# A change to a kernel

A Trainium2 kernel in raw Bass. Each change is traced through the code before it is run; then its result is given, and at the end why.

## The inputs

From the reference program:

~~~python
kernel_name = 'mk_vit_tower_d4_tok_img1024_r4_005dec'
~~~

The reference program's inputs, by name, type and shape:

~~~text
x: float32 [4, 512, 256, 4]
L0_tok_weight: float32 [256, 4]
L0_tok_weighted_sum: float32 [256, 256]
L0_attn_Wq: float32 [256, 256]
L0_attn_bq: float32 [256]
L0_attn_Wk: float32 [256, 256]
L0_attn_bk: float32 [256]
L0_attn_Wv: float32 [256, 256]
L0_attn_bv: float32 [256]
L0_attn_Wo: float32 [256, 256]
L0_attn_bo: float32 [256]
L0_attn_Wks: float32 [256]
L0_attn_bks: float32 []
L0_ffn_w_gate: float32 [768, 256]
L0_ffn_w_up: float32 [768, 256]
L0_ffn_w_down: float32 [256, 768]
L1_attn_wq: float32 [256, 256]
L1_attn_bq: float32 [256]
L1_attn_wk: float32 [256, 256]
L1_attn_bk: float32 [256]
L1_attn_wv: float32 [256, 256]
L1_attn_bv: float32 [256]
L1_attn_wo: float32 [256, 256]
L1_attn_bo: float32 [256]
L1_attn_gamma: float32 [256]
L1_attn_beta: float32 [256]
L1_attn_pe: float32 [1, 1250, 256]
L1_ffn_sim_matrix: float32 [256, 16]
L1_ffn_gates: float32 [16]
L1_ffn_q_proj: float32 [16, 256, 64]
L1_ffn_k_proj: float32 [16, 256, 64]
L1_ffn_v_proj: float32 [16, 256, 64]
L1_ffn_o_proj: float32 [16, 64, 256]
L2_attn_W_spin: float32 [256, 256]
L2_attn_b_spin: float32 [256]
L2_attn_W_global: float32 [256, 256]
L2_attn_W_J: float32 [256, 256]
L2_attn_beta: float32 [1]
L2_ffn_w_gate: float32 [704, 256]
L2_ffn_w_up: float32 [704, 256]
L2_ffn_w_down: float32 [256, 704]
L3_attn_qkv_w: float32 [256, 768]
L3_attn_qkv_b: float32 [768]
L3_attn_out_w: float32 [256, 256]
L3_attn_out_b: float32 [256]
L3_attn_g_attn: float32 [256]
L3_attn_b_attn: float32 [256]
L3_attn_g1: float32 [256]
L3_attn_b1: float32 [256]
L3_attn_g2: float32 [256]
L3_attn_b2: float32 [256]
L3_attn_w_ctx: float32 [256, 256]
L3_attn_w_x: float32 [256, 256]
L3_attn_b_inl: float32 [256]
L3_attn_ff_w1: float32 [256, 1024]
L3_attn_ff_b1: float32 [1024]
L3_attn_ff_w2: float32 [1024, 256]
L3_attn_ff_b2: float32 [256]
L3_ffn_attn_mask: bool [1024, 1024]
L3_ffn_Wg: float32 [256, 16]
L3_ffn_Wq: float32 [16, 256, 64]
L3_ffn_bq: float32 [16, 64]
L3_ffn_Wkv: float32 [16, 256, 128]
L3_ffn_bkv: float32 [16, 128]
L3_ffn_Wo: float32 [16, 64, 256]
L3_ffn_bo: float32 [256]
L3_ffn_ln_g: float32 [256]
L3_ffn_ln_b: float32 [256]
~~~

## The kernel

This version passes the check below. Parts that the changes do not touch are left out, as marked.

~~~python
from contextlib import ExitStack, contextmanager
import numpy as np
import concourse.bass as bass
import concourse.mybir as mybir
F32 = mybir.dt.float32
BF16 = mybir.dt.bfloat16
U32 = mybir.dt.uint32
I16 = mybir.dt.int16
U16 = mybir.dt.uint16
ALU = mybir.AluOpType
ACT = mybir.ActivationFunctionType
AX = mybir.AxisListType
ds = bass.ds
P = 128
B, T, C = 4, 512, 256
N = B * T
NT = N // P
CT = C // P
TPB = T // P
H, D = 16, 16
GH = 4
NG = H // GH
# ... lines 23 to 43 left out
def stage(k, name, sems, buffers=(), psum=()):
    nc = k.nc
    mine = {x: nc.alloc_semaphore(f"{name}_{x}") for x in sems}
# ... lines 47 to 50 left out
        s.ps = ctx.enter_context(nc.psum_tensor(f"{name}_ps", [P, 8, 512], F32))
        s.block = ctx.enter_context(nc.Block())
# ... lines 53 to 76 left out
def copy_rows(ap, n):
    return ap.rearrange("p (a b) -> p a b", b=n)
class ConstantMaker:
# ... lines 80 to 118 left out
    def vector(self, dve):
# ... lines 120 to 122 left out
        nc.vector.tensor_copy(c.identb[:, :], c.ident[:, :]).then_inc(s["c_col"], 1)
# ... lines 124 to 135 left out
def token_mixer(k, c, h, w0, w1):
    nc = k.nc
    KT = 4 * CT
    with stage(k, "tok", ["w", "wb", "wk", "x0", "x1", "xj1", "xj2", "xj3", "x_free", "y", "y_free"]
# ... lines 140 to 145 left out
        first = [s["x0"], s["xj1"], s["xj2"], s["xj3"]]
# ... lines 147 to 149 left out
        def _(sp):
            k.load(sp, copy_rows(s["ws"][:, :], C), "tok_wsT", s["w"], "(a p) o -> p a o", p=P)
            k.load(sp, s["wd"][0:1, :], "tok_wT", s["w"])
            for b in range(B):
# ... lines 154 to 157 left out
                else:
                    for j in range(TPB):
                        sp.dma_start(copy_rows(xs[0][:, :], T)[:, :, j * P:(j + 1) * P],
                                     xT[:, :, j * P:(j + 1) * P]).then_inc(first[j], 16)
# ... lines 162 to 166 left out
        def _(pool):
            clear_retired(k, pool)
            pool.wait_ge(s["w"], 32)
            nc.gpsimd.partition_broadcast(s["wd"][:, :], s["wd"][0:1, :], P).then_inc(s["wb"], 1)
            pool.wait_ge(s["wb"], 1)
            maker.gpsimd(pool)
        @s.block.vector
        def _(dve):
            dve.wait_ge(s["wb"], 1)
# ... lines 176 to 183 left out
        def _(pe):
            pe.wait_ge(s["wk"], KT)
            for b in range(B):
                if b:
                    pe.wait_ge(xsem[b % 2], 16 * (b // 2 + 1))
                for j in range(TPB):
                    if b == 0:
                        pe.wait_ge(first[j], 16)
# ... lines 192 to 201 left out
        def _(act):
            for t in range(NT):
# ... lines 204 to 206 left out
                nc.scalar.copy(h[:, t * C:(t + 1) * C], s.ps[:, t % 4, 0:C]).then_inc(s["y_free"], 1)
# ... lines 208 to 211 left out
CORE_STEPS = B * NG
# ... lines 213 to 215 left out
def attention_slots(sparse, tri):
    row, col = {}, {}
# ... lines 218 to 220 left out
        col[key] = len(col)
# ... lines 222 to 241 left out
        for kt in range(TPB):
# ... lines 243 to 248 left out
    for rho in range(LEAD):
        for j in range(GH):
            max_tile(rho, j)
    q("shift", 0)
    for n in range(CORE_STEPS):
        b, g = n // NG, n % NG
        for kt in range(TPB):
            per_bank = heads_per_bank(T - kt * P if tri else T)
            for j in range(GH):
# ... lines 258 to 260 left out
            if kt == 2 and n + 1 < CORE_STEPS:
# ... lines 262 to 266 left out
            if g == 1 and b + 1 < B and sparse:
                if kt < 2:
                    r("cnt", b + 1, kt)
                else:
                    q("mask", b + 1, 2 * kt - 4)
                    q("mask", b + 1, 2 * kt - 3)
            if n == CORE_STEPS - 1 and kt == 1:
# ... lines 274 to 289 left out
            if g == 3 and b + 2 < B:
                if kt < 3:
                    r("qk", b + 2, kt + 1)
                elif sparse:
                    r("key", b + 2)
    r("back", CORE_STEPS - 1)
# ... lines 296 to 299 left out
def attention(k, c, name, h, src, pre, w, out_mode, mask, x=None, ctx_out=None, more=None, load_here=False, then=None):
    nc = k.nc
    R = 16 * PARTS
    G4 = TPB * C
    sparse, causal = mask == "sparse", mask == "causal"
    tri = sparse or causal
    row, col = attention_slots(sparse, tri)
# ... lines 307 to 313 stand in the diff
            ("lob", 4 * T, BF16), ("v", 2 * G4, F32), ("att", 2 * G4, F32), ("afb", 4 * C, F32),
            ("qs", NG * GH * T, BF16), ("ks_", NG * GH * T, BF16), ("pt", 2 * GH * T, F32), ("selb", GH, BF16),
            ("nmf", 2 * NT, F32), ("mtb", 2 * TPB * 32, BF16), ("mrow", 2 * T, BF16),
            ("vsb", 2 * TPB * GH * 32, F32), ("osb", T, F32), ("rden", TPB * GH, F32)]
    if pre != "pe":
        bufs += [("xnb", G4, F32)]
    if twice:
        bufs += [("var2", NT, F32), ("rsv2", NT, F32)]
    if then is not None:
# ... lines 323 to 329 stand in the diff
        ks = [s["ks_"][:, i * G:(i + 1) * G] for i in range(NG)]
        pt = [s["pt"][:, i * G:(i + 1) * G] for i in range(2)]
        nm = [s["nmf"][:, i * NT:(i + 1) * NT] for i in range(2)]
        mt = [s["mtb"][:, i * TPB * 32:(i + 1) * TPB * 32] for i in range(2)]
        mrow = [s["mrow"][:, i * T:(i + 1) * T] for i in range(2)]
        VW = TPB * GH * 32
        vs = [s["vsb"][:, i * VW:(i + 1) * VW] for i in range(2)]
# ... lines 337 to 340 left out
        hi, mid, lo = ([s[n][:, i * T:(i + 1) * T] for i in range(4)] for n in ("hib", "midb", "lob"))
        ld, wr = [s["ld0"], s["ld1"], s["ld2"], s["ld3"]], [s["wr0"], s["wr1"], s["wr2"], s["wr3"]]
        res = h if out_mode == "h" else x
        if sparse:
            maskb = [s["maskb"][:, i * TPB * T:(i + 1) * TPB * T] for i in range(2)]
            maskt = [s["maskt"][:, i * TPB * T:(i + 1) * TPB * T] for i in range(2)]
        def normed(b):
            return x[:, b * G4:(b + 1) * G4] if pre == "pe" else s["xnb"][:, :]
# ... lines 349 to 358 left out
        def exp_slot(n, kt, j):
            return col["exp", n, kt, j // per_bank(kt)]
        def max_width(t):
            return (t + 1) * P if tri else T
        class Step:
            def __init__(self, n):
                self.n, self.b, self.g, self.par, self.bp = n, n // NG, n % NG, n % 2, n // NG % 2
        def step(n):
            return Step(n) if 0 <= n < CORE_STEPS else None
        @s.block.sync
        def _(sp):
# ... lines 370 to 372 left out
            def load(x):
# ... lines 374 to 376 left out
                for slot, (a_, b_) in enumerate(slots):
                    for dst, q, m in ((qs, 0, a_), (ks, 1, b_)):
                        part = scratch[x.b, m, q, x.g * GH * D:(x.g + 1) * GH * D]
                        sp.dma_start(copy_rows(dst[x.g][D * slot:D * slot + D, :], T),
                                     part.rearrange("(h d) n -> d h n", d=D)).then_inc(ld[x.g], 16)
            def store(b, m):
                u = 4 * b + m
                for n, buf, sem in ((0, hi, s["hi"]), (1, mid, s["mid"]), (2, lo, s["lo"])):
# ... lines 385 to 394 left out
            for n in range(CORE_STEPS):
                x_ = Step(n)
                if n + 3 < CORE_STEPS:
                    if n:
                        sp.wait_ge(s["st"], exp_slot(n - 1, TPB - 1, GH - 1) + 1)
# ... lines 400 to 408 left out
        def _(pe):
# ... lines 410 to 413 left out
            def col_slot(u):
                if u >= 3:
                    pe.wait_ge(s["ex"], u - 2)
                return col_bank(u)
            def x_transposes(b, a):
                if a == 0:
                    pe.wait_ge(s["xn"], b + 1)
# ... lines 421 to 427 left out
            def qk(b, m):
                if m == 0:
                    pe.wait_ge(s["ex"], col["x", b, 1] + 1)
# ... lines 431 to 461 left out
            def mask_transposes(b, kt):
# ... lines 463 to 465 left out
                for q in range(kt, TPB):
                    mm = nc.tensor.matmul(s.ps[:, bank, q * P:(q + 1) * P],
                                          maskb[b % 2][:, q * T + kt * P:q * T + (kt + 1) * P], c.identb[:, :],
# ... lines 469 to 479 left out
            def output(b, i):
                pe.wait_ge(s["ex"], col["att", b, i] + 1)
# ... lines 482 to 488 left out
            def last_transposes(a):
                pe.wait_ge(s["mx"], row["back", CORE_STEPS - 3 + 2 * a] + 1)
# ... lines 491 to 495 left out
            def last_output(a):
                if a == 0:
                    pe.wait_ge(s["mx"], last_rows + 1)
                pe.wait_ge(s["ex"], col["att", B - 1, a] + 1)
# ... lines 500 to 507 left out
            def rows(x, t, j):
                W = max_width(t)
                per_slot = min(GH, 2 * heads_per_bank(W))
                u = row["max", x.n, t, j // per_slot]
                first = row_slot(u) if j % per_slot == 0 else row_bank(u)
                bank = first + j % per_slot // heads_per_bank(W)
                o = j % heads_per_bank(W) * W
                fold = sparse and t == 0
                mm = nc.tensor.matmul(s.ps[:, bank, o:o + W], qs[x.g][0:R, j * T + t * P:j * T + (t + 1) * P],
                                      ks[x.g][0:R, j * T:j * T + W], start=True, stop=not causal and not fold)
                if causal:
                    mm = nc.tensor.matmul(s.ps[:, bank, o + t * P:o + W], c.identb[:, :], c.causal[:, :], start=False,
                                          stop=True)
                if fold:
                    mm = nc.tensor.matmul(s.ps[:, bank, o:o + P], c.fold[:, :], c.lnm[:, 0:P], start=False, stop=True)
                if (j + 1) % per_slot == 0:
                    mm.then_inc(s["sc"], 1)
            def columns(x, kt, j):
                q0 = kt * P if tri else 0
                W = T - q0
# ... lines 528 to 540 stand in the diff
                q0 = kt * P if tri else 0
                if kt == 0:
                    pe.wait_ge(s["vs"], x.n + 1)
                    if x.n:
# ... lines 545 to 550 stand in the diff
                                          vs[x.par][:, (kt * GH + j) * 32:(kt * GH + j + 1) * 32],
                                          pt[kt % 2][:, j * T + q0:(j + 1) * T], start=kt == 0, stop=kt == TPB - 1)
                mm.then_inc(s["ov"], 1)
            def maxima_to_rows(x):
                pe.wait_ge(s["nmd"], x.n + 1)
                bank = col_slot(col["shift", x.n])
                for t in range(TPB):
                    mm = nc.tensor.matmul(s.ps[96:P, bank, t * P:(t + 1) * P], mt[x.par][:, t * 32:(t + 1) * 32],
                                          c.identb[:, :], start=True, stop=True)
                mm.then_inc(s["st"], 1)
            def back_to_tokens(x):
                pe.wait_ge(s["of"], x.n + 1)
# ... lines 563 to 567 left out
            def between_tiles(x, kt):
# ... lines 569 to 571 left out
                if g == 1 and b + 1 < B and sparse:
# ... lines 573 to 591 left out
                if g == 3 and b + 2 < B and kt == 3 and sparse:
                    key_row(b + 2)
            def rows_ahead(n, kt, j):
                x, t = step((TPB * n + kt + LEAD) // TPB), (kt + LEAD) % TPB
                if x is not None:
# ... lines 597 to 602 left out
            pe.wait_ge(s["wq"], 2 + CT * sparse)
            for m in range(4):
                qk(0, m)
            if sparse:
# ... lines 607 to 625 left out
            for n in range(CORE_STEPS):
                before, x_, after = step(n - 1), Step(n), step(n + 1)
# ... lines 628 to 652 left out
        def _(dve):
            ch = Chain(dve, s["dve"])
            mv = s["mv"]
            def stats(first, last):
# ... lines 657 to 661 left out
                one.then_inc(s["var"], 1)
            def deviations(first, last, n):
                dve.wait_ge(s["sd"], n + 1)
                at = slice(first, last)
                ch.link(nc.vector.reciprocal(s["rsv"][:, at], s["sdv"][:, at]))
                if twice:
                    one = mv[:, 2 * first:2 * last].rearrange("p (t s) -> p t s", s=2)[:, :, 1]
                    ch.link(nc.vector.tensor_tensor(s["var2"][:, at], one, s["rsv"][:, at], ALU.mult))
                    nc.vector.tensor_tensor(s["var2"][:, at], s["var2"][:, at], s["rsv"][:, at], ALU.mult
                                            ).then_inc(s["v2"], 1)
            def second_deviations(first, last, n):
                if twice:
                    at = slice(first, last)
                    dve.wait_ge(s["sd2"], n + 1)
                    ch.link(nc.vector.reciprocal(s["rsv2"][:, at], s["var2"][:, at]))
            def normalise_tile(b, j):
                t = TPB * b + j
                to = x[:, t * C:(t + 1) * C] if twice else normed(b)[:, j * C:(j + 1) * C]
# ... lines 680 to 685 left out
            def normalise_end(b, one):
# ... lines 687 to 693 left out
                one.then_inc(s["xn"], 1)
# ... lines 695 to 697 left out
            def qk_rest(b, m):
                bank = wait_slot(row["qk", b, m])
                u = 4 * b + m
                dve.wait_ge(s["hi"], u + 1)
                if u >= 4:
                    dve.wait_ge(s["lo"], u - 3)
                nc.vector.scalar_tensor_tensor(rest[u % 4], s.ps[:, bank, :], w.bqk[:, m:m + 1], hi[u % 4], ALU.add,
                                               ALU.subtract).then_inc(s["mx"], 1)
            def qk_low(b, m):
                u = 4 * b + m
                dve.wait_ge(s["mid"], u + 1)
                dve.wait_ge(s["mx"], row["qk", b, m] + 1)
                nc.vector.tensor_tensor(lo[u % 4], rest[u % 4], mid[u % 4], ALU.subtract).then_inc(s["lo"], 1)
# ... lines 711 to 723 left out
            def comparison(b, j):
# ... lines 725 to 729 left out
                ch.link(nc.vector.tensor_tensor_reduce(s["junk"][:, :], s["ksr"][:, j * P:(j + 1) * P], c.ident[:, :],
                                                       1.0, 0.0, ALU.mult, ALU.add, cols[:, j:j + 1]))
                ch.link(nc.vector.scalar_tensor_tensor(s["eq"][:, :], s["ksr"][:, :], cols[:, j:j + 1],
                                                       c.before[:, j * T:(j + 1) * T], ALU.is_equal, ALU.mult))
                nc.vector.scalar_tensor_tensor(s["gb"][:, j * T:(j + 1) * T], s["ksr"][:, :], cols[:, j:j + 1],
                                               s["eq"][:, :], ALU.is_lt, ALU.add).then_inc(s["g"], 1)
                dve.wait_ge(s["g"], TPB * b + j + 1)
            def mask_pair(b, a):
                bank = wait_slot(row["cnt", b, a])
                to = maskb[b % 2][:, 2 * a * T:2 * (a + 1) * T]
                one = nc.vector.tensor_scalar(copy_rows(to, T), s.ps[:, bank:bank + 2, :], 63.5, NEG, ALU.is_ge,
                                              ALU.mult)
                if a == 0:
                    ch.link(one)
                    first = maskb[b % 2][0:64, 0:P]
                    one = nc.vector.tensor_tensor(first, first, c.lnlo[0:64, :], ALU.add)
                one.then_inc(s["mx"], 1)
            def output(b, i):
# ... lines 748 to 751 left out
                dve.wait_ge(s["pre"], 2 * b + i + 1)
# ... lines 753 to 755 left out
                to = out_part(res, b, i)
                nc.vector.tensor_tensor(to, to, s.ps[:, bank, :], ALU.add).then_inc(s["mx"], 1)
            def output_stats(b, j):
# ... lines 759 to 765 left out
                nc.vector.tensor_reduce(s["top"][:, t:t + 1], part, AX.X, ALU.max)
                one = nc.vector.tensor_reduce(s["bottom"][:, t:t + 1], part, AX.X, ALU.min)
                if j == TPB - 1:
# ... lines 769 to 771 left out
                    one.then_inc(s["hb"], 1)
            def output_extremes():
                mean = then.mv[:, :].rearrange("p (t s) -> p t s", s=2)[:, :, 0]
                dve.wait_ge(s["hb"], B)
                ch.mark(nc.vector.tensor_tensor(s["top"][:, :], s["top"][:, :], mean, ALU.subtract))
                ch.link(nc.vector.tensor_tensor(s["bottom"][:, :], mean, s["bottom"][:, :], ALU.subtract))
                ch.link(nc.vector.tensor_tensor(s["top"][:, :], s["top"][:, :], s["bottom"][:, :], ALU.max))
                dve.wait_ge(s["hsd"], 1)
                ch.link(nc.vector.reciprocal(then.rsv[:, :], s["hstt"][:, 0:NT]))
                ch.link(nc.vector.tensor_tensor(s["top"][:, :], s["top"][:, :], then.rsv[:, :], ALU.mult))
                nc.vector.tensor_reduce(s["most"][:, :], s["top"][:, :], AX.X, ALU.max).then_inc(s["hm"], 1)
            def maxima(x, t, part):
# ... lines 784 to 787 left out
                first = GH * t + n_ * part
# ... lines 789 to 803 left out
                nc.vector.tensor_reduce(nm[x.par][:, first:first + n_], scores, AX.X, ALU.max).then_inc(s["mx"], 1)
# ... lines 805 to 861 left out
            dve.wait_ge(s["wb"], w.spreads)
# ... lines 863 to 870 left out
            nc.vector.tensor_scalar(w.bqk[:, 0:2], w.bqk[:, 0:2], 0.25, None, ALU.mult).then_inc(s["wq"], 1)
            wq = copy_rows(w.wqk[:, :], 2 * C)[:, :, 0:C]
            nc.vector.tensor_scalar(wq, wq, 0.25, None, ALU.mult).then_inc(s["wq"], 1)
            if sparse:
                for i in range(CT):
                    nc.vector.tensor_copy(w.wks[:, i * P:(i + 1) * P],
                                          w.wksc[:, i:i + 1].to_broadcast([P, P])).then_inc(s["wq"], 1)
            stats(TPB, NT)
            deviations(TPB, NT, 1)
            dve.wait_ge(s["wq"], 2 + CT * sparse)
            if pre != "pe" and not twice:
# ... lines 882 to 897 left out
            if sparse:
# ... lines 899 to 901 left out
            if sparse:
# ... lines 903 to 905 left out
                mask_pair(0, 1)
            for m in range(4):
                qk_rest(1, m)
                if m:
                    qk_low(1, m - 1)
            qk_low(1, 3)
            if sparse:
                key_row(1)
            dve.wait_ge(s["zero"], 1)
            def maxima_ahead(n, kt, part):
                x, t = step((TPB * n + kt + LEAD) // TPB), (kt + LEAD) % TPB
                if x is None or part and heads_per_bank(max_width(t)) > 1:
                    return
                maxima(x, t, part)
            def split_ahead(n, kt):
                x, t = step((TPB * n + kt + LEAD) // TPB), (kt + LEAD) % TPB
                if x is not None and t == TPB - 1:
                    split(x)
            for rho in range(LEAD):
                maxima_ahead(0, rho - LEAD, 0)
                maxima_ahead(0, rho - LEAD, 1)
                split_ahead(0, rho - LEAD)
            for n in range(CORE_STEPS):
                before, x_ = step(n - 1), Step(n)
                for kt in range(TPB):
                    maxima_ahead(n, kt, 0)
                    amid_tile(x_, kt)
                    maxima_ahead(n, kt, 1)
                    split_ahead(n, kt)
                    if kt == 2 and before is not None:
                        back_to_tokens(before)
                    between_tiles(x_, kt)
            back_to_tokens(Step(CORE_STEPS - 1))
            for i in range(2):
                output(B - 1, i)
                if then is not None:
                    output_stats(B - 1, 2 * i)
                    output_stats(B - 1, 2 * i + 1)
            if then is not None:
                output_extremes()
        @s.block.scalar
        def _(act):
# ... lines 948 to 950 left out
            def deviation(first, last):
                nc.scalar.activation(s["sdv"][:, first:last],
                                     s["mv"][:, 2 * first:2 * last].rearrange("p (t s) -> p t s", s=2)[:, :, 1],
                                     ACT.Sqrt, bias=c.eps[:, 0:1]).then_inc(s["sd"], 1)
            def second_deviation(first, last, n):
                if twice:
                    act.wait_ge(s["v2"], n + 1)
                    nc.scalar.activation(s["var2"][:, first:last], s["var2"][:, first:last], ACT.Sqrt, bias=c.eps[:, 0:1]
                                         ).then_inc(s["sd2"], 1)
            def x_copy(b, a):
                bank = wait_slot(col["x", b, a])
                nc.scalar.copy(copy_rows(xf, T)[:, :, a * 256:(a + 1) * 256], copy_rows(s.ps[:, bank, :], 256)
                               ).then_inc(s["ex"], 1)
            def qk_high(b, m):
# ... lines 965 to 967 left out
                    act.wait_ge(wr[u % 4], 48 * (u // 4))
                nc.scalar.activation(hi[u % 4], s.ps[:, row_bank(row["qk", b, m]), :], ACT.Identity,
                                     bias=w.bqk[:, m:m + 1]).then_inc(s["hi"], 1)
            def qk_mid(b, m):
                u = 4 * b + m
                act.wait_ge(s["mx"], row["qk", b, m] + 1)
# ... lines 974 to 981 stand in the diff
            def rows_out(x):
                bank = wait_slot(col["shift", x.n])
                if x.n >= 2:
                    act.wait_ge(s["rp"], x.n - 1)
                nc.scalar.copy(mrow[x.par][96:P, :], s.ps[96:P, bank, :]).then_inc(s["ex"], 1)
            def sums_out(x):
                act.wait_ge(s["ov"], 4 * x.n + 4)
                nc.scalar.copy(s["osb"][:, :], s.ps[:, 7, :]).then_inc(s["of"], 1)
            def between_tiles(x, kt):
                b, g = x.b, x.g
                if g == 1 and b + 1 < B and sparse and kt >= 2:
# ... lines 993 to 1004 left out
            act.wait_ge(s["var"], 1)
# ... lines 1006 to 1009 left out
            act.wait_ge(s["var"], 2)
            deviation(TPB, NT)
            second_deviation(TPB, NT, 1)
            for m in range(4):
                qk_high(0, m)
                if m:
                    qk_mid(0, m - 1)
            qk_mid(0, 3)
# ... lines 1018 to 1023 stand in the diff
                qk_high(1, m)
                if m:
                    qk_mid(1, m - 1)
            qk_mid(1, 3)
            act.wait_ge(s["sel"], 1)
            for i in range(NG):
                nc.scalar.copy(copy_rows(ks[i][96:P, :], T), s["selb"][96:P, :, None].to_broadcast([32, GH, T])
                               ).then_inc(s["ks"], 1)
            act.wait_ge(s["ks"], NG)
            rows_out(Step(0))
            for n in range(CORE_STEPS):
                before, x_, after = step(n - 1), Step(n), step(n + 1)
                for kt in range(TPB):
                    if 4 * n + kt >= 2:
                        act.wait_ge(s["ov"], 4 * n + kt - 1)
                    q0 = kt * P if tri else 0
                    heads = per_bank(kt)
                    for part in range(GH // heads):
                        bank = wait_slot(col["exp", n, kt, part])
                        to = copy_rows(pt[kt % 2], T)[:, part * heads:(part + 1) * heads, q0:T]
                        nc.scalar.activation(to, copy_rows(s.ps[:, bank, 0:heads * (T - q0)], T - q0), ACT.Exp
                                             ).then_inc(s["ex"], 1)
                        if part == 0 and x_.g == 3 and x_.b + 2 < B:
                            qk_mid(x_.b + 2, kt)
                    if kt == 0 and before is not None:
                        sums_out(before)
                    if kt == 2 and after is not None:
                        rows_out(after)
                    between_tiles(x_, kt)
                    if after is None and kt == 1:
                        att_copy(B - 1, 0)
            sums_out(Step(CORE_STEPS - 1))
            att_copy(B - 1, 1)
            if then is not None:
                nc.scalar.activation(s["warm"][:, :], c.eps[:, 0:1], ACT.Sqrt)
                act.wait_ge(s["hb"], B)
                nc.scalar.activation(s["hstt"][:, 0:NT], then.mv[:, :].rearrange("p (t s) -> p t s", s=2)[:, :, 1], ACT.Sqrt,
                                     bias=c.eps[:, 0:1]).then_inc(s["hsd"], 1)
        @s.block.gpsimd
        def _(pool):
# ... lines 1064 to 1069 stand in the diff
                                            channel_multiplier=1))
            nc.gpsimd.affine_select(out=s["selb"][96:P, :], in_=s["selb"][96:P, :], compare_op=ALU.not_equal,
                                    fill=-1.0, base=-GH, pattern=[[-1, GH]], channel_multiplier=1).then_inc(s["sel"], 1)
            pool.wait_ge(s["sel"], 1)
            ch.link(nc.gpsimd.memset(s["vsb"][:, :], 0.0))
            ch.link(nc.gpsimd.memset(s["vsb"][:, :].rearrange("p (m d) -> p m d", d=32)[:, :, D:D + 1], 1.0))
            pool.wait_ge(w.early_loaded, w.early_loads)
            w.spread(s["wb"])
            def spread(x):
# ... lines 1079 to 1082 left out
                nc.gpsimd.tensor_copy(
                    vs[x.par].rearrange("p (t h d) -> p t h d", t=TPB, d=32)[:, :, :, 0:D],
                    v[x.bp].rearrange("p (t g h d) -> p t g h d", t=TPB, g=NG, d=D)[:, :, x.g]
                ).then_inc(s["vs"], 1)
            def spread_rows(x):
                pool.wait_ge(s["ex"], col["shift", x.n] + 1)
                nc.gpsimd.tensor_copy(copy_rows(qs[x.g][96:P, :], T),
                                      mrow[x.par][96:P, None, :].to_broadcast([32, GH, T])).then_inc(s["rp"], 1)
            def hide_future(x, kt, half):
                pool.wait_ge(s["ex"], exp_slot(x.n, kt, 2 * half + 1) + 1)
# ... lines 1093 to 1098 stand in the diff
                nc.gpsimd.tensor_tensor(r_, r_, w.bo[:, None, :].to_broadcast([P, 2, C]), ALU.add).then_inc(s["pre"], 1)
            pool.wait_ge(s["wb"], w.spreads)
            spread_rows(Step(0))
            pool.wait_ge(s["rp"], 1)
            spread(Step(0))
            for n in range(CORE_STEPS):
                x_, after = Step(n), step(n + 1)
                for kt in range(TPB):
                    if kt == 3 and after is not None:
# ... lines 1108 to 1113 stand in the diff
                        pool.wait_ge(s["rp"], n + 2)
# ... lines 1115 to 1120 stand in the diff
                        add_bias(x_.b, kt)
            if more is not None and more.spread is not None:
                pool.wait_ge(s["pre"], 2 * B)
                pool.wait_ge(s["rp"], CORE_STEPS)
                pool.wait_ge(s["vs"], CORE_STEPS)
                pool.wait_ge(more.loaded, more.loads)
                more.spread()
            if then is not None:
                pool.wait_ge(s["pre"], 2 * B)
                pool.wait_ge(s["hm"], 1)
                nc.gpsimd.partition_all_reduce(then.most, s["most"][:, :], P, bass.bass_isa.ReduceOp.max).then_inc(s["hall"], 1)
def norm_tiles(k, dve, ch, s, src, dst, b, n):
# ... lines 1133 to 1139 left out
    last.then_inc(s["var"], 1)
    dve.wait_ge(s["sd"], n + 1)
# ... lines 1142 to 1146 left out
def norm_sd(k, c, act, s, n):
    act.wait_ge(s["var"], n + 1)
    k.nc.scalar.activation(s["sdv"][:, :], s["mv"][:, :].rearrange("p (t s) -> p t s", s=2)[:, :, 1], ACT.Sqrt,
                           bias=c.eps[:, 0:1]).then_inc(s["sd"], 1)
# ... lines 1151 to 1167 left out
def quantised_buffers(k, ctx, name, gate=None):
    w = Weights()
    w.gate = gate if gate is not None else ctx.enter_context(k.nc.sbuf_tensor(f"{name}_gate", [P, FT * C], F32))
    w.up, w.down = (ctx.enter_context(k.nc.sbuf_tensor(f"{name}_{n}", [P, FT * C], F32)) for n in ("up", "down"))
    return w
class WeightQuantiser:
    SEMS = ["q_ld", "q_dve", "q_q", "q_tr", "q_cp"]
    W = FT * C
    @staticmethod
    def buffers(kind):
        W = WeightQuantiser.W
# ... lines 1179 to 1181 left out
        self.k, self.c, self.s, self.name, self.w, self.kind, self.bank = k, c, s, name, w, kind, bank
        self.chain = None
    def load(self, sp):
        W, s = self.W, self.s
# ... lines 1186 to 1192 left out
    def steps(self, dve, i):
        nc, s, kind, W = self.k.nc, self.s, self.kind, self.W
# ... lines 1195 to 1205 left out
        top = 7.0 if kind == "int4" else 6.0
# ... lines 1207 to 1225 left out
        nc, s, W = self.k.nc, self.s, self.W
# ... lines 1227 to 1240 left out
    def scalar(self, act):
        nc, s, w = self.k.nc, self.s, self.w
        for n in range(9):
            act.wait_ge(s["q_tr"], n + 1)
            dst = (w.gate, w.up, w.down)[n // 3]
            nc.scalar.copy(dst[:, (n % 3) * T:(n % 3 + 1) * T], s.ps[:, self.bank + n % 4, :]).then_inc(s["q_cp"], 1)
QMAX = 32767.0
def quantised_norm(k, ctx):
    n = Weights()
    n.mv, n.rsv, n.sc = (ctx.enter_context(k.nc.sbuf_tensor(f"f0_{m}", [P, cols], F32))
                         for m, cols in (("mv", 2 * NT), ("rsv", NT), ("sc", 16)))
    n.col = {m: n.sc[:, i:i + 1] for i, m in enumerate(
        ("maxx", "maxg", "maxu", "maxs", "maxo", "sx", "rx", "sg", "rg", "su", "ru", "ss", "rs", "so", "ro", "t"))}
    n.most = n.col["maxx"]
    return n
def quantised_ffn(k, c, h, w, w1, normed):
    nc = k.nc
    with ExitStack() as ctx:
        def sb(n, cols, dt=F32):
            return ctx.enter_context(nc.sbuf_tensor(f"f0_{n}", [P, cols], dt))
        sc, col = normed.sc, normed.col
        def scale(ch, m, unit, s_, r_):
# ... lines 1263 to 1270 left out
        def integers(ch, out, v, r, top=QMAX):
            ch.link(nc.vector.tensor_scalar(out, v, r, MAGIC, ALU.mult, ALU.add))
            return nc.vector.tensor_scalar(out, out, MAGIC, top, ALU.subtract, ALU.min)
        with ExitStack() as big:
            G = big.enter_context(nc.sbuf_tensor("f0_G", [P, FT * N], F32))
# ... lines 1276 to 1285 left out
            with stage(k, "f0u", ["dve", "xi", "tr", "xf", "gu", "ev", "seen", "m", "all", "su", "ua"],
# ... lines 1287 to 1336 left out
                def _(act):
# ... lines 1338 to 1350 left out
                    for n in range(HALF, 2 * HALF):
                        act.wait_ge(s["gu"], n + 1)
                        nc.scalar.copy(G[:, columns(n)], s.ps[:, 2 + n % 6, :]).then_inc(s["ev"], 1)
# ... lines 1354 to 1469 left out
            with stage(k, "f0d", ["dve", "sc", "r", "x", "sgn", "o", "y", "yd"], [("oib", 2 * FT * T, I16)]) as s:
# ... lines 1471 to 1519 left out
                def _(act):
                    act.wait_ge(s["sc"], 1)
                    for j in range(TPB):
                        nc.scalar.activation(oi[0][:, :, tile_cut(j)], batch(G, 0)[:, :, tile_cut(j)], ACT.Identity,
                                             scale=col["ro"]).then_inc(s["r"], 1)
                    for b in range(1, B):
                        if b >= 2:
                            act.wait_ge(s["o"], through(b - 2))
                        nc.scalar.activation(oi[b % 2], batch(G, b), ACT.Identity, scale=col["ro"]).then_inc(s["r"], 1)
# ... lines 1529 to 1553 left out
def all_stats(k, dve, ch, s, src):
# ... lines 1555 to 1560 left out
    last.then_inc(s["var"], 1)
    dve.wait_ge(s["var"], 1)
    dve.wait_ge(s["sd"], 1)
    ch.link(nc.vector.reciprocal(s["rsv"][:, :], s["sdv"][:, :]))
def all_sd(k, c, act, s):
    act.wait_ge(s["var"], 1)
    k.nc.scalar.activation(s["sdv"][:, :], s["mv"][:, :].rearrange("p (t s) -> p t s", s=2)[:, :, 1], ACT.Sqrt,
                           bias=c.eps[:, 0:1]).then_inc(s["sd"], 1)
# ... lines 1569 to 1616 left out
def pe_turn(k, c, ps, src, sem, width=C):
# ... lines 1618 to 1624 left out
def act_turn(k, act, ps, dst, wait, n, done):
    for a in range(2):
        act.wait_ge(wait, 2 * n + a + 1)
        k.nc.scalar.copy(copy_rows(dst, T)[:, :, a * 256:(a + 1) * 256], copy_rows(ps[:, a, :], 256)).then_inc(done, 1)
# ... lines 1629 to 1637 left out
def mixture_weights(k, ctx, gamma, beta):
    nc = k.nc
    m = Weights()
    def sb(n, cols, dt=F32):
        return ctx.enter_context(nc.sbuf_tensor(f"m_{n}", [P, cols], dt))
    m.wq, m.wo, m.sim, m.gates = sb("wq", CT * 3 * EH), sb("wo", EH // P * C), sb("sim", CT * E), sb("gates", E)
# ... lines 1644 to 1658 left out
def spin_weights(k, ctx, room):
    p = Weights()
    p.wsp, p.wj, p.wg = (room[:, i * CT * C:(i + 1) * CT * C] for i in range(3))
    p.bc, p.br, p.beta = (ctx.enter_context(k.nc.sbuf_tensor(f"p_{n}", [P, cols], F32))
# ... lines 1663 to 1675 left out
def mixture(k, c, h, y1, gamma, beta, m, spin):
    nc = k.nc
    wq, wo, sim, gates = m.wq, m.wo, m.sim, m.gates
    sems = ["dve", "rt_dve", "at_dve", "var1", "sd1", "g1", "b1", "hd", "var", "sd", "nd", "trx", "xf",
# ... lines 1680 to 1690 left out
    with stage(k, "m_r", sems, bufs) as s:
# ... lines 1692 to 1695 left out
        p, pt = ([s[n][:, i * T:(i + 1) * T] for i in range(TPB)] for n in ("pb", "ptb"))
# ... lines 1697 to 1881 left out
        def _(act):
            def first_deviation(b):
                act.wait_ge(s["var1"], b + 1)
                nc.scalar.activation(s["sdv"][:, :], s["mv"][:, :].rearrange("p (t s) -> p t s", s=2)[:, :, 1], ACT.Sqrt,
                                     bias=c.eps[:, 0:1]).then_inc(s["sd1"], 1)
            def deviation(b):
# ... lines 1888 to 1890 left out
                nc.scalar.activation(s["nn"][:, :], s["mv"][:, :].rearrange("p (t s) -> p t s", s=2)[:, :, 1], ACT.Sqrt,
                                     scale=float(C))
                nc.scalar.activation(s["sdv"][:, :], s["mv"][:, :].rearrange("p (t s) -> p t s", s=2)[:, :, 1], ACT.Sqrt,
                                     bias=c.eps[:, 0:1]).then_inc(s["sd"], 1)
# ... lines 1895 to 1909 left out
            def exponentials(b, j):
# ... lines 1911 to 1914 left out
                nc.scalar.activation(p[j][:, 0:(j + 1) * P], s.ps[:, 3 - j % 2, 0:(j + 1) * P], ACT.Exp,
                                     bias=s["nmb"][:, j:j + 1], accum_out=s["denb"][:, j:j + 1]).then_inc(s["ex"], 1)
# ... lines 1917 to 2014 left out
                    cr.link(nc.vector.tensor_reduce(s["top"][:, :], l3, AX.X, ALU.max))
                    tt(k3, l3, each(s["top"]), ALU.is_equal)
                    tt(k3, k3, s["desc"][:, None, :].to_broadcast([P, TPB, E]), ALU.mult)
                    cr.link(nc.vector.tensor_reduce(s["top"][:, :], k3, AX.X, ALU.max))
# ... lines 2019 to 2034 left out
                cr.link(nc.vector.tensor_reduce(s["top"][:, :], g3, AX.X, ALU.max))
                nc.vector.tensor_tensor(g3, g3, each(s["top"]), ALU.subtract).then_inc(s["gtr"], 1)
# ... lines 2037 to 2156 left out
def fp4_front(k, ctx):
    f = Weights()
    f.x, f.xq, f.stt, f.mv, f.sdv, f.rsv = (
        ctx.enter_context(k.nc.sbuf_tensor(f"f2_{n}", [P, cols], F32))
# ... lines 2161 to 2202 left out
def spin_attention(k, c, h, w2, spin, f2):
    nc = k.nc
    wsp, wj, wg, bc, br, beta = spin.wsp, spin.wj, spin.wg, spin.bc, spin.br, spin.beta
    with ExitStack() as ctx:
        def sb(n, cols, dt=F32):
            return ctx.enter_context(nc.sbuf_tensor(f"p_{n}", [P, cols], dt))
# ... lines 2209 to 2211 left out
        W = CT * T
        with stage(k, "p_s", ["dve", "var", "sd", "xn", "tr", "xf", "sf", "sfd", "ef", "efd", "st", "std", "mfi", "gi",
# ... lines 2214 to 2220 left out
            first, rest = (0, TPB), (TPB, NT)
# ... lines 2222 to 2274 left out
            def _(act):
                def deviation(n, tiles):
                    act.wait_ge(s["var"], n + 1)
                    nc.scalar.activation(s["sdv"][:, slice(*tiles)],
                                         s["mv"][:, :].rearrange("p (t s) -> p t s", s=2)[:, slice(*tiles), 1], ACT.Sqrt,
                                         bias=c.eps[:, 0:1]).then_inc(s["sd"], 1)
# ... lines 2281 to 2283 left out
                for b in range(B):
                    for m in range(CT):
# ... lines 2286 to 2288 left out
                        nc.scalar.activation(S[:, b * W + m * T:b * W + (m + 1) * T], s.ps[:, 2 + m, :], ACT.Identity,
                                             bias=bc[:, m:m + 1], accum_out=s["sum"][:, b % 2 * CT + m:b % 2 * CT + m + 1]
# ... lines 2291 to 2293 left out
                    for m in range(CT):
                        act.wait_ge(s["ef"], 2 * b + m + 1)
                        nc.scalar.activation(E[:, b * W + m * T:b * W + (m + 1) * T], s.ps[:, 6 + m, :], ACT.Identity,
                                             scale=C ** -0.5).then_inc(s["efd"], 1)
# ... lines 2298 to 2350 left out
        with stage(k, "p_a", ["sc", "mx", "ex", "pt", "pc", "o", "od", "th", "dve", "yd", "agg", "sd", "chx", "nd", "xq"],
# ... lines 2352 to 2354 left out
            p, pt = ([s[n][:, i * T:(i + 1) * T] for i in range(2)] for n in ("pb", "ptb"))
# ... lines 2356 to 2467 left out
def fp4_ffn(k, c, h, w, w3, f2):
    nc = k.nc
    NP = NT // 2
    I = 704
    HI = I // 2
    HB_ = 2 * I // 16
    with ExitStack() as ctx:
        def sb(n, cols, dt=F32):
            return ctx.enter_context(nc.sbuf_tensor(f"f2_{n}", [P, cols], dt))
        with stage(k, "f2a", ["dve", "dvex", "var", "sd", "pad", "xq", "tr", "xf", "gu", "si", "mu", "hq", "ht", "hf", "y", "yd"],
# ... lines 2478 to 2480 left out
            hb = [s["hbb"][:, i * 2 * I:(i + 1) * 2 * I] for i in range(2)]
# ... lines 2482 to 2632 left out
def inertial_attention(k, c, h, out, w):
# ... lines 2634 to 2636 left out
    with ExitStack() as ctx:
        def sb(n, cols, dt=F32):
            return ctx.enter_context(nc.sbuf_tensor(f"i_{n}", [P, cols], dt))
# ... lines 2640 to 2660 left out
def inertial_steps(k, c, x, cx, xs, wc, wx, bi, gb1, late):
    nc = k.nc
    W = CT * T
    ALPHA, BETA = 2.0 - DT - DT * DT, 1.0 - DT
    with stage(k, "i_s", ["dve", "var", "sd", "nd", "trc", "ctx", "cp", "cf", "gb", "trx", "xf",
# ... lines 2666 to 2739 left out
        def _(act):
# ... lines 2741 to 2744 left out
            def context_out(b):
                for m in range(CT):
                    act.wait_ge(s["cp"], 2 * b + m + 1)
                    nc.scalar.activation(cf[b][:, m * T:(m + 1) * T], s.ps[:, 2 * (b % 2) + m, :], ACT.Identity,
                                         bias=bi[:, m:m + 1]).then_inc(s["cf"], 1)
            def turned_state(b):
                for i in range(CT):
                    act.wait_ge(s["trx"], 2 * b + i + 1)
                    nc.scalar.activation(xf[b][:, i * T:(i + 1) * T], s.ps[:, 6 + i, :], ACT.Identity,
                                         scale=gb1[:, i:i + 1], bias=gb1[:, CT + i:CT + i + 1]).then_inc(s["xf"], 1)
# ... lines 2755 to 2781 left out
            nc.vector.tensor_scalar(gb1[:, :], gb1[:, :], 1.0 / (DT * DT), None, ALU.mult).then_inc(s["gb"], 1)
# ... lines 2783 to 2797 left out
                    nc.vector.scalar_tensor_tensor(new, old, 1.0 - DT * DT, u[b], ALU.mult, ALU.add).then_inc(s["xn"], 1)
                else:
                    dve.wait_ge(s["y"], at - B + 1)
                    nc.vector.scalar_tensor_tensor(new, new, BETA, u[b], ALU.mult, ALU.add).then_inc(s["xn"], 1)
# ... lines 2802 to 2824 left out
def gelu_ffn(k, c, h, x, xs, gb2, w1, b1, w2, b2, HT, out):
# ... lines 2826 to 2828 left out
    with stage(k, "i_f", ["dve", "var", "sd", "nd", "xb", "tr", "xf", "hp", "hd", "y", "hx", "yd", "ld", "gb", "lvar",
# ... lines 2830 to 2835 left out
        var = s["mv"][:, :].rearrange("p (t s) -> p t s", s=2)[:, :, 1]
# ... lines 2837 to 2854 left out
        def _(pe):
            def down(b):
                pe.wait_ge(s["hd"], HT * (b + 1))
                for j in range(TPB):
# ... lines 2859 to 2861 left out
                    to = s.ps[:, 6 + n % 2, 0:C]
# ... lines 2863 to 2889 left out
        def _(act):
            def deviation(t0, n):
                nc.scalar.activation(s["sdv"][:, t0:t0 + n], var[:, t0:t0 + n], ACT.Sqrt,
                                     bias=c.eps[:, 0:1]).then_inc(s["sd"], 1)
# ... lines 2894 to 2905 left out
            for b in range(B):
                for i in range(CT):
                    act.wait_ge(s["tr"], 2 * b + i + 1)
                    nc.scalar.activation(xf[b % 2][:, i * T:(i + 1) * T], s.ps[:, i, :], ACT.Identity,
                                         scale=gb2[:, i:i + 1], bias=gb2[:, CT + i:CT + i + 1]).then_inc(s["xf"], 1)
# ... lines 2911 to 2913 left out
                for m in range(HT):
# ... lines 2915 to 2922 left out
                    nc.scalar.activation(hid[b % 2][:, m * T:(m + 1) * T], s.ps[:, 2 + n % 4, :], ACT.Gelu,
                                         bias=b1[:, m:m + 1]).then_inc(s["hd"], 1)
# ... lines 2925 to 2988 left out
def attention_weights(k, ctx, name, sparse=False, pre=None, rows=None):
    nc = k.nc
    w = Weights()
    def sb(n, cols):
        return ctx.enter_context(nc.sbuf_tensor(f"{name}_{n}", [P, cols], F32))
# ... lines 2994 to 3006 left out
    def place(ctx):
        w.wqk, w.wv, w.wo = (ctx.enter_context(nc.sbuf_tensor(f"{name}_{n}", [P, cols], F32))
# ... lines 3009 to 3035 left out
def build(nc, dram, out):
    k = Core(nc, dram)
    with ExitStack() as top:
        def sb(n, cols, dt=F32):
            return top.enter_context(nc.sbuf_tensor(n, [P, cols], dt))
# ... lines 3041 to 3043 left out
        c.identb, c.fold, c.tri, c.onesb, c.lnm, c.lnlo, c.causal = (
            sb(n, P, BF16) for n in ("identb", "fold", "tri", "onesb", "lnm", "lnlo", "causal"))
        c.before, c.future = (sb(n, TPB * T, BF16) for n in ("before", "future"))
# ... lines 3047 to 3128 left out
~~~

## The check

Each version is built for the chip and then run in the instruction-level simulator with its race detector on. The run must end, and the outputs must be finite and agree with the reference within bounds. A version can fail by a data race, a semaphore race, a deadlock, NaN or inf, wrong values, a read of memory that it has not written, or a refusal by the build. The simulator fills memory that was never written with NaN and refuses most reads of bytes that still belong to an earlier tile.

## Change 1, to the kernel above

~~~diff
--- before.py
+++ after.py
@@ -307,7 +307,7 @@
     last_rows = max(u for key, u in row.items() if key[0] == "max")
     scratch = nc.dram_tensor(f"{name}_scratch", [B, 3, 2, C, T], BF16, kind="Internal").ap()
     twice = pre == "affine"
-    sems = ["var", "sd", "sd2", "v2", "dve", "pre", "hb", "hsd", "hm", "hall", "wq", "wb", "xn", "hi", "mid", "lo", "wr0", "wr1", "wr2", "wr3", "ld0", "ld1", "ld2", "ld3",
+    sems = ["big", "var", "sd", "sd2", "v2", "dve", "pre", "hb", "hsd", "hm", "hall", "wq", "wb", "xn", "hi", "mid", "lo", "wr0", "wr1", "wr2", "wr3", "ld0", "ld1", "ld2", "ld3",
             "zero", "sel", "pool", "ks", "st", "ex", "sc", "mx", "nmd", "rp", "vs", "ov", "of", "msk", "g"]
     bufs = [("stt", NT * 6, F32), ("mv", NT * 2, F32), ("sdv", NT, F32), ("rsv", NT, F32),
             ("xfb", CT * T, F32), ("rb", 4 * T, F32), ("hib", 4 * T, BF16), ("midb", 4 * T, BF16),
@@ -323,7 +323,7 @@
         bufs += [("hstt", NT * 6, F32), ("top", NT, F32), ("bottom", NT, F32), ("most", 1, F32), ("warm", 1, F32)]
     if sparse:
         bufs += [("maskb", 2 * TPB * T, BF16), ("maskt", 2 * TPB * T, BF16), ("ksr", T, F32), ("kcol", TPB, F32),
-                 ("junk", P, F32), ("eq", T, F32), ("gb", TPB * T, BF16)]
+                 ("junk", P, F32), ("large", 1, F32), ("eq", T, F32), ("gb", TPB * T, BF16)]
     with stage(k, name, sems, bufs) as s:
         G = GH * T
         qs = [s["qs"][:, i * G:(i + 1) * G] for i in range(NG)]
@@ -528,13 +528,12 @@
                 u = exp_slot(x.n, kt, j)
                 bank = col_slot(u) if j % per_bank(kt) == 0 else col_bank(u)
                 o = j % per_bank(kt) * W
+                first = sparse and kt == 0
                 mm = nc.tensor.matmul(s.ps[:, bank, o:o + W], ks[x.g][:, j * T + kt * P:j * T + (kt + 1) * P],
-                                      qs[x.g][:, j * T + q0:(j + 1) * T], start=True, stop=not sparse)
-                if sparse:
-                    mm = nc.tensor.matmul(s.ps[:, bank, o:o + W], c.identb[:, :],
-                                          maskt[x.bp][:, kt * T + q0:(kt + 1) * T], start=False, stop=kt > 0)
-                    if kt == 0:
-                        mm = nc.tensor.matmul(s.ps[:, bank, 0:P], c.fold[:, :], c.lnm[:, 0:P], start=False, stop=True)
+                                      qs[x.g][:, j * T + q0:(j + 1) * T], start=True, stop=not first)
+                if first:
+                    nc.tensor.matmul(s.ps[:, bank, o:o + W], c.identb[:, :], maskt[x.bp][:, 0:T], start=False, stop=False)
+                    mm = nc.tensor.matmul(s.ps[:, bank, 0:P], c.fold[:, :], c.lnm[:, 0:P], start=False, stop=True)
                 if (j + 1) % per_bank(kt) == 0:
                     mm.then_inc(s["st"], 1)
             def values(x, kt):
@@ -545,6 +544,8 @@
                         pe.wait_ge(s["of"], x.n)
                 if causal:
                     pe.wait_ge(s["msk"], 2 * (TPB * x.n + kt + 1))
+                if sparse and kt:
+                    pe.wait_ge(s["msk"], 2 * ((TPB - 1) * x.n + kt))
                 pe.wait_ge(s["ex"], exp_slot(x.n, kt, GH - 1) + 1)
                 for j in range(GH):
                     mm = nc.tensor.matmul(s.ps[32 * j:32 * j + 32, 7, q0:T],
@@ -974,8 +975,11 @@
                 nc.scalar.copy(mid[u % 4], rest[u % 4]).then_inc(s["mid"], 1)
             def mask_copy(b, kt):
                 bank = wait_slot(col["mask", b, kt])
-                nc.scalar.copy(maskt[b % 2][:, kt * T + kt * P:(kt + 1) * T], s.ps[:, bank, kt * P:T]
-                               ).then_inc(s["ex"], 1)
+                to, of = maskt[b % 2][:, kt * T + kt * P:(kt + 1) * T], s.ps[:, bank, kt * P:T]
+                if kt == 0:
+                    nc.scalar.copy(to, of).then_inc(s["ex"], 1)
+                else:
+                    nc.scalar.activation(to, of, ACT.Relu, bias=s["large"][:, 0:1], scale=3.2e8).then_inc(s["ex"], 1)
             def att_copy(b, i):
                 bank = wait_slot(col["att", b, i])
                 nc.scalar.copy(af(i), s.ps[:, bank, :]).then_inc(s["ex"], 1)
@@ -1018,6 +1022,7 @@
             x_copy(1, 0)
             x_copy(1, 1)
             if sparse:
+                act.wait_ge(s["big"], 1)
                 for kt in range(TPB):
                     mask_copy(0, kt)
             for m in range(4):
@@ -1064,6 +1069,8 @@
             clear_retired(k, pool)
             ch = Chain(pool, s["pool"])
             nc.gpsimd.memset(s["mtb"][:, :], 0.0).then_inc(s["zero"], 1)
+            if sparse:
+                nc.gpsimd.memset(s["large"][:, :], 3e38).then_inc(s["big"], 1)
             ch.link(nc.gpsimd.memset(s["selb"][:, :], 0.0))
             ch.link(nc.gpsimd.affine_select(out=s["selb"][96:P, :], in_=s["selb"][96:P, :],
                                             compare_op=ALU.not_equal, fill=-1.0, base=0, pattern=[[-1, GH]],
@@ -1093,6 +1100,11 @@
                 block = copy_rows(pt[kt % 2], T)[:, 2 * half:2 * half + 2, kt * P:(kt + 1) * P]
                 nc.gpsimd.affine_select(out=block, in_=block, compare_op=ALU.is_ge, fill=0.0, base=0,
                                         pattern=[[0, 2], [1, P]], channel_multiplier=-1).then_inc(s["msk"], 1)
+            def hide_masked(x, kt, half):
+                pool.wait_ge(s["ex"], max(exp_slot(x.n, kt, 2 * half + 1), col["mask", x.b, kt]) + 1)
+                block = copy_rows(pt[kt % 2], T)[:, 2 * half:2 * half + 2, kt * P:T]
+                top = maskt[x.bp][:, None, kt * T + kt * P:(kt + 1) * T].to_broadcast([P, 2, T - kt * P])
+                nc.gpsimd.tensor_tensor(block, block, top, ALU.min).then_inc(s["msk"], 1)
             def add_bias(b, i):
                 pool.wait_ge(s["st"], col["x", b, 1] + 1)
                 r_ = copy_rows(out_part(res, b, i), C)
@@ -1108,6 +1120,8 @@
                         pool.wait_ge(s["vs"], n + 1)
                         if causal:
                             pool.wait_ge(s["msk"], 2 * (TPB * n + 3))
+                        if sparse:
+                            pool.wait_ge(s["msk"], 2 * ((TPB - 1) * n + 2))
                         if x_.g == 3:
                             pool.wait_ge(s["pre"], 2 * x_.b + 2)
                         spread_rows(after)
@@ -1115,6 +1129,9 @@
                     if causal:
                         hide_future(x_, kt, 0)
                         hide_future(x_, kt, 1)
+                    if sparse and kt:
+                        hide_masked(x_, kt, 0)
+                        hide_masked(x_, kt, 1)
                     if kt == 3 and after is not None:
                         spread(after)
                     if kt < 2 and x_.g == 3:
~~~

### Trace

1. The hunks in order.
 - `sems` gains `"big"`.
 - `bufs` gains `("large", 1, F32)` under `sparse`.
 - `columns`: the mask matmul and the fold matmul now run only for `first = sparse and kt == 0`.
 - `values`: a PE wait on `msk` at 2*(3n+kt) for `sparse and kt`.
 - `mask_copy`: for kt > 0 it becomes a Relu with scale 3.2e8 and bias `large`.
 - ACT waits `big` ≥ 1 before the first `mask_copy`.
 - Pool memsets `large` to 3e38 and increments `big`.
 - `hide_masked` is new: Pool takes the min of `pt` and `maskt`, incrementing `msk`.
 - Pool gets a self-wait on `msk` at 2*(3n+2) before `spread_rows(after)`.
 - Two `hide_masked` calls per (n, kt) are added for kt 1, 2 and 3.

2. `large`. It is 4 bytes per partition, written by `memset(s["large"][:, :], 3e38).then_inc(s["big"], 1)`. Its readers are the Relus. The first is in the prelude after `act.wait_ge(s["big"], 1)`, and later ones follow on the same queue. The bias is a `[P,1]` fp32 pointer operand, which the Trainium skill's ScalarE page allows. No other increment of `big` is printed. The write is ordered before every read.

3. PSUM groups in `columns`. For kt=0, W=512, so there is one head per bank and o=0. QK has start=True and stop=False, the mask follows with stop=False over 512 columns, then the fold with stop=True over 0:P. `maskt[x.bp][:, 0:T]` equals the old slice at kt=0. For kt=1, 2, 3, W is 384, 256, 128, and each head is one matmul with start=True, stop=True, at `o = j % per_bank(kt) * W`. A later head's start clears written bits of the bank, but nothing accumulates afterwards, so no partial sum is lost. In the causal and unmasked cases `first` is False, so stop=True as before. `st` is still incremented by the last matmul of each bank.

4. Does every key tile still get its mask? Tile 0 gets it additively. For the others the Relu gives relu(3.2e8*m + 3e38). With m=0 it is 3e38, finite in bf16 (maximum about 3.39e38). The masked value is NEG, whose definition is left out. The scale fits NEG = -1e30: -3.2e38 + 3e38 = -2e37, so 0. Rounding -1e30 to bf16 moves it by at most 0.4 percent, giving 3.187e38 to 3.213e38, above 3e38 and below the fp32 limit. A much smaller NEG would leave the mask open. The printed lines do not give the number, so this stays a residual risk.

5. Does any value other than 0 or NEG reach tiles 1 to 3? `mask_pair` adds `c.lnlo` to `maskb[b % 2][0:64, 0:P]` only when a=0. That is query tile 0, key columns 0 to 127, hence key tile 0 alone, which keeps the plain copy. The fold on `rows` is for t=0 only, matching the kt=0 fold. Tiles 1 to 3 hold just the is_ge times NEG product.

6. Future keys on the diagonal of tiles 1 to 3. The old version had only `maskt` there, so the mask already carried the future, unless the left-out end of `mask_transposes` adds a second term. Two terms would still be negative before Relu, which ought to end in 0. That cannot be settled from printed lines.

7. Exponentials without a mask. exp(score - max) can exceed 1 at masked keys, since the shift is taken over kept keys. Overflow needs a gap above 88. With normalised inputs and 16-wide heads scaled by 0.25 that is unlikely. After min, masked weights are exactly 0 and kept ones unchanged. The denominators come from the ones column in `vsb` through the same `pt`, so they agree.

8. Shapes. At kt=1 `block` is [P, 2, 384], from `kt * P:T`; `top` is `maskt` columns 512+128 to 1024, 384 wide, broadcast to [P, 2, 384]. At kt=3 both are 128 wide, `top` from 1920 to 2048. ACT wrote `q0:T` with q0=kt*P, the same columns. The transposed mask has keys on partitions, as `pt` has. Both operands are in SBUF, so Pool may touch them; fp32 and bf16 inputs meet in fp32. The preceding Pool instruction writes none of the bytes that `hide_masked` reads, so it leaves no cross-core read.

9. Does Pool read `pt` after ACT finished? `hide_masked` waits `max(exp_slot(x.n, kt, 2 * half + 1), col["mask", x.b, kt]) + 1`. For kt=1 (one head per bank) half 0 waits head 1's slot, and half 1 head 3's. For kt=3 both halves share one slot. The `ex` count follows ACT order, so heads 0 and 1 are covered. The max covers the mask, whose key is the one `mask_copy` uses.

10. `msk` counts. Each step adds 6. PE at n=0, kt=1 waits 2, matching two hides; n=0, kt=3 waits 6; n=7, kt=2 waits 2*(21+2)=46, which is 42 + 4; n=15, kt=3 waits 96, the total of 16*6. Pool's self-wait at n=0 is 4, the hides of kt 1 and 2, and at n=7 again 46. All counts match increments already issued. For kt=0 PE needs no wait because Pool does not alter that tile.

11. Can ACT overwrite `pt[kt%2]` while Pool works on it? ACT at (n, kt) waits `ov` ≥ 4n+kt-1, which means `values` two tiles back is done. That one waited for `msk` of its own tile. For n=1, kt=1: `ov` ≥ 4 means values(0,3), after `msk` ≥ 6. The reuse is ordered through PE.

12. Can ACT overwrite `maskt` while Pool reads it? The mask of b+2 is written at batch b+1, g=1, kt ≥ 2, into buffer b%2. Pool's last read of batch b is at n=4b+3, kt=3. For b=0 ACT is at n=5, kt=2, having waited `ov` ≥ 21. That passes values(3,3), which waited `msk` ≥ 24, all hides of steps 0 to 3. This was the riskiest ordering, since PE no longer reads those tiles, and `pe.wait_ge(s["msk"], ...)` carries it.

13. Is there a cycle? Pool at (n,3) runs `spread_rows(after)` before its hides, and so waits for the shift copy, which ACT makes at kt=2 ahead of exp(n,3). PE gives that slot before values(n,3), if it follows the column slot order; its loop is left out. The `msk` ≥ 2*(3n+2) wait needs only hides of kt 1 and 2, which need exp(n,1) and exp(n,2). exp(n,3) needs values(n,1), not `vs` of n+1. `spread(after)` behind the kt=3 hides delays values(n+1,0), and exp(n,3) does not depend on it. `add_bias(b,1)` now follows the kt=1 hides, and its `pre` is taken up by outputs later. No cycle appears among the printed waits.

14. Weighing. No race, count error or cycle is found. Remaining doubts are the unseen NEG, the hidden PE loop and whether the build takes ALU.min on Pool, on which the Trainium skill does not say. The riskiest access is Pool's in-place min on `pt`, closed by the `msk` wait in `values` together with the `ov` wait on ACT. The forecast is that the version will pass.

Verdict before the run: it passes the check (chance of passing: 81 in 100).

### Result

The version was refused by the build.

~~~text
AssertionError: tensor_tensor on nc.gpsimd: min with in0 dt.float32, in1 dt.bfloat16 and out dt.float32 has no Pool-engine datapath: with a floating-point out the Pool engine runs only pow, or add, subtract and mult on floating-point inputs (neuron-cc: NCC_IBIR766 "the Pool engine only supports pow/add/subtract/mult for float TensorTensor", or NCC_IXCG966 / NCC_IXCG083 when in0 is a 32- or 64-bit integer); use nc.vector.tensor_tensor
  line 3074, in build: attention(k, c, "a0", h, h, None, w, "h", "sparse", then=n0)
  line 1067, in attention: @s.block.gpsimd
  line 1133, in _: hide_masked(x_, kt, 0)
  line 1107, in hide_masked: nc.gpsimd.tensor_tensor(block, block, top, ALU.min).then_inc(s["msk"], 1)
~~~

## Trying a fix

The build stops in `attention(k, c, "a0", ..., "sparse", ...)` at `hide_masked(x_, kt, 0)`, on the added `nc.gpsimd.tensor_tensor(block, block, top, ALU.min)`. `block` is fp32 from `pt`, `top` is bf16 from `maskt`, and the output is fp32. With a floating-point output a Pool `tensor_tensor` takes only pow, or add, subtract and mult on floating-point inputs. Step 14 left `ALU.min` as a doubt. The repair needs an allowed op that zeroes masked weights and keeps the others. A multiply does so if `maskt` holds 1 for kept and 0 for masked keys, so the 3e38 of `large` and the scale 3.2e8 must go too: relu(0 + 1) = 1, relu(NEG + 1) = 0. A minimum on DVE would need new waits and a place in its order; Pool keeps every `msk` count.

~~~diff
--- before.py
+++ after.py
@@ -980,5 +980,5 @@
                     nc.scalar.copy(to, of).then_inc(s["ex"], 1)
                 else:
-                    nc.scalar.activation(to, of, ACT.Relu, bias=s["large"][:, 0:1], scale=3.2e8).then_inc(s["ex"], 1)
+                    nc.scalar.activation(to, of, ACT.Relu, bias=s["large"][:, 0:1]).then_inc(s["ex"], 1)
             def att_copy(b, i):
                 bank = wait_slot(col["att", b, i])
@@ -1071,5 +1071,5 @@
             nc.gpsimd.memset(s["mtb"][:, :], 0.0).then_inc(s["zero"], 1)
             if sparse:
-                nc.gpsimd.memset(s["large"][:, :], 3e38).then_inc(s["big"], 1)
+                nc.gpsimd.memset(s["large"][:, :], 1.0).then_inc(s["big"], 1)
             ch.link(nc.gpsimd.memset(s["selb"][:, :], 0.0))
             ch.link(nc.gpsimd.affine_select(out=s["selb"][96:P, :], in_=s["selb"][96:P, :],
@@ -1105,5 +1105,5 @@
                 block = copy_rows(pt[kt % 2], T)[:, 2 * half:2 * half + 2, kt * P:T]
                 top = maskt[x.bp][:, None, kt * T + kt * P:(kt + 1) * T].to_broadcast([P, 2, T - kt * P])
-                nc.gpsimd.tensor_tensor(block, block, top, ALU.min).then_inc(s["msk"], 1)
+                nc.gpsimd.tensor_tensor(block, block, top, ALU.mult).then_inc(s["msk"], 1)
             def add_bias(b, i):
                 pool.wait_ge(s["st"], col["x", b, 1] + 1)
~~~

The message lists mult on floating-point inputs as allowed, and 0 and 1 are exact in bf16, so kept weights stay unchanged. Semaphore counts, shapes and buffers do not move. The risk that stays is an overflowed exponential at a masked key: inf times 0 is NaN. That needs a score about 88 above the kept maximum, which is unlikely with normalised inputs. A race or cycle in the left-out loops could also still show; a pass is the likelier outcome. Chance of passing: 82 in 100.

The patched version passed the check.

The run confirms that Pool takes the multiply and that waits and outputs hold in the simulator; the patched version was not run on a chip. The patch cures the fault and keeps the masking on Pool. As arithmetic it gives up the minimum's guard: inf times 0 is NaN, where min gives 0. That `relu(NEG + 1) = 0` assumes a left-out `NEG` of at most -1, which the passing run supports. No other printed line has the slip.

## Why change 1 failed

By the build's message, a Pool `tensor_tensor` with a floating-point output may only be pow, or add, subtract and mult on floating-point inputs. The mixed dtypes are not the stated fault; the list excludes the operation. Before the change the sparse mask was added by TensorE matmuls into PSUM, and the one printed Pool `tensor_tensor`, in `add_bias`, used `ALU.add`, which the rule allows.

On a chip. The build refuses this version, so no program exists and nothing reaches a chip.

The trace in hindsight. Step 8 fell short. It allowed the operands with "Both operands are in SBUF, so Pool may touch them; fp32 and bf16 inputs meet in fp32." Memory reach and dtype conversion were checked, but whether Pool has this operation was not.

Step 14 did name the doubt, "whether the build takes ALU.min on Pool", and then forecast a pass and ranked the in-place min as a matter of ordering only. The Trainium skill's GPSIMD page has an engine-selection table that steers elementwise add, mul and max to VectorE on grounds of speed, so it was no licence for a min on Pool.

The printed code showed the novelty. The printed Pool compute calls are `memset`, `tensor_copy`, `affine_select`, `partition_broadcast`, `partition_all_reduce` and one `tensor_tensor`, in `add_bias`, with `ALU.add`. The min was the first of its kind there, with a float output declared by `bufs`.

The recounted `msk` values, 46 and 96, and the reuse orders in steps 11 and 12 hold. The refused build never tested them, but the patched version keeps those waits and passed.

To carry over. When a change puts an elementwise `tensor_tensor` on the Pool engine, check the ALU operation together with the output dtype: by the build's message, a floating-point output allows only pow, or add, subtract and mult on floating-point inputs. Settle that before tracing semaphores.
